# Layer-norm inverse roots split per batch, with their places in the first pass over the feed-forward blocks re-spaced

A Trainium2 kernel in raw Bass, reviewed for correctness before it was run.

## The reference

~~~python
import numpy as np
import jax
import jax.numpy as jnp
def _softmax(x, axis=-1):
    return jax.nn.softmax(x, axis=axis)
def _gelu(x):
    return jax.nn.gelu(x, approximate=True)
def _silu(x):
    return jax.nn.silu(x)
def _sigmoid(x):
    return jax.nn.sigmoid(x)
def _layernorm(x, axis=-1, eps=1e-05):
    m = jnp.mean(x, axis=axis, keepdims=True)
    v = jnp.var(x, axis=axis, keepdims=True)
    return (x - m) / jnp.sqrt(v + eps)
def _scatter_add(tgt, idx, src, axis=0):
    return tgt.at[idx].add(src)
def _segment_sum(src, seg, n):
    return jax.ops.segment_sum(src, seg, n)
kernel_name = 'mk_recurrent_d1_jaxref_r8_7a787b'
def setup_inputs(seed: int=0):
    np.random.seed(seed)
    _w = jnp.asarray
    def _L0_attn_setup():
        import jax, jax.numpy as jnp
        import numpy as np
        NUM_HEADS = 1
        LN_EPS = 1e-05
        key = jax.random.key(seed)
        ks = jax.random.split(key, 4)
        B, L, D = (8, 512, 128)
        x = jax.random.normal(ks[0], (B, L, D), dtype=jnp.float32)
        qkv_w = jax.random.normal(ks[1], (3 * D, D), dtype=jnp.float32) * np.float32(np.sqrt(1.0 / D))
        qkv_b = jnp.zeros((3 * D,), dtype=jnp.float32)
        proj_w = jax.random.normal(ks[2], (D, D), dtype=jnp.float32) * np.float32(np.sqrt(1.0 / D))
        proj_b = jnp.zeros((D,), dtype=jnp.float32)
        return {'x': x, 'norm_w': jnp.ones((D,), dtype=jnp.float32), 'norm_b': jnp.zeros((D,), dtype=jnp.float32), 'qkv_w': qkv_w, 'qkv_b': qkv_b, 'proj_w': proj_w, 'proj_b': proj_b}
    _L0_attn_in = _L0_attn_setup()
    def _L0_ffn_setup():
        import jax, jax.numpy as jnp
        import numpy as np
        TOP_K = 8
        key = jax.random.key(seed)
        ks = jax.random.split(key, 5)
        B, S, H = (2, 256, 128)
        E, F = (16, 352)
        return {'hidden_states': jax.random.normal(ks[0], (B, S, H), dtype=jnp.float32), 'router_w': jax.random.normal(ks[1], (E, H), dtype=jnp.float32) * (1.0 / np.sqrt(H)), 'gate_w': jax.random.normal(ks[2], (E, F, H), dtype=jnp.float32) * (1.0 / np.sqrt(H)), 'up_w': jax.random.normal(ks[3], (E, F, H), dtype=jnp.float32) * (1.0 / np.sqrt(H)), 'down_w': jax.random.normal(ks[4], (E, H, F), dtype=jnp.float32) * (1.0 / np.sqrt(F))}
    _L0_ffn_in = _L0_ffn_setup()
    _d = {'L0_attn_x': _L0_attn_in['x'], 'L0_attn_norm_w': _L0_attn_in['norm_w'], 'L0_attn_norm_b': _L0_attn_in['norm_b'], 'L0_attn_qkv_w': _L0_attn_in['qkv_w'], 'L0_attn_qkv_b': _L0_attn_in['qkv_b'], 'L0_attn_proj_w': _L0_attn_in['proj_w'], 'L0_attn_proj_b': _L0_attn_in['proj_b'], 'L0_ffn_router_w': _L0_ffn_in['router_w'], 'L0_ffn_gate_w': _L0_ffn_in['gate_w'], 'L0_ffn_up_w': _L0_ffn_in['up_w'], 'L0_ffn_down_w': _L0_ffn_in['down_w']}
    _x0 = _d['L0_attn_x']
    _d['L0_attn_x'] = jax.random.normal(jax.random.fold_in(jax.random.key(seed), 1), (4, 512, 128), dtype=_x0.dtype)
    del _x0
    return _d
def reference(L0_attn_x, L0_attn_norm_w, L0_attn_norm_b, L0_attn_qkv_w, L0_attn_qkv_b, L0_attn_proj_w, L0_attn_proj_b, L0_ffn_router_w, L0_ffn_gate_w, L0_ffn_up_w, L0_ffn_down_w):
    def _L0_attn_ref(x, norm_w, norm_b, qkv_w, qkv_b, proj_w, proj_b):
        import jax, jax.numpy as jnp
        import numpy as np
        NUM_HEADS = 1
        LN_EPS = 1e-05
        B, L, D = x.shape
        H = NUM_HEADS
        mu = jnp.mean(x, axis=-1, keepdims=True)
        var = jnp.mean(jnp.square(x - mu), axis=-1, keepdims=True)
        h = (x - mu) / jnp.sqrt(var + LN_EPS) * norm_w + norm_b
        qkv = h @ qkv_w.T + qkv_b
        qkv = qkv.reshape(B * H, L // H, 3, D)
        q, k, v = (qkv[..., 0, :], qkv[..., 1, :], qkv[..., 2, :])
        scale = np.float32(1.0 / np.sqrt(L // H))
        w = jax.nn.softmax(jnp.einsum('ncq,nck->nqk', q, k * scale), axis=2)
        a = jnp.einsum('nqk,nck->ncq', w, v)
        a = a.reshape(B, L, D)
        return a @ proj_w.T + proj_b + x
    def _L0_ffn_ref(hidden_states, router_w, gate_w, up_w, down_w):
        import jax, jax.numpy as jnp
        import numpy as np
        TOP_K = 8
        B, S, H = hidden_states.shape
        E = router_w.shape[0]
        x = hidden_states.reshape(-1, H)
        T = x.shape[0]
        logits = x @ router_w.T
        topk_vals, topk_idx = jax.lax.top_k(logits, TOP_K)
        topk_w = jax.nn.softmax(topk_vals, axis=-1)
        dense_w = jnp.zeros((T, E), dtype=x.dtype).at[jnp.arange(T)[:, None], topk_idx].add(topk_w)
        g = jnp.einsum('th,efh->etf', x, gate_w)
        u = jnp.einsum('th,efh->etf', x, up_w)
        h = jax.nn.silu(g) * u
        out_e = jnp.einsum('etf,ehf->eth', h, down_w)
        out = jnp.einsum('te,eth->th', dense_w, out_e)
        return out.reshape(B, S, H)
    x = L0_attn_x
    xn = _layernorm(x, axis=-1)
    s = _L0_attn_ref(xn, L0_attn_norm_w, L0_attn_norm_b, L0_attn_qkv_w, L0_attn_qkv_b, L0_attn_proj_w, L0_attn_proj_b)
    g = _silu(_L0_ffn_ref(xn, L0_ffn_router_w, L0_ffn_gate_w, L0_ffn_up_w, L0_ffn_down_w))
    x = x + s * g
    return x
_drawn_inputs = setup_inputs
def setup_inputs(seed=0):
    import zlib
    import numpy as np
    out = dict(_drawn_inputs(seed))
    spreads = {'L0_attn_norm_w': (1.0, 0.2),
     'L0_attn_norm_b': (0.0, 0.393),
     'L0_attn_qkv_b': (0.0, 0.351),
     'L0_attn_proj_b': (0.0, 0.561)}
    factors = {}
    for name, (base, spread) in spreads.items():
        noise = np.random.default_rng([zlib.crc32(name.encode()), seed]).standard_normal(out[name].shape)
        drawn = base * np.exp(spread * noise) if base else spread * noise
        out[name] = jnp.asarray(drawn.astype(out[name].dtype))
    for name, factor in factors.items():
        out[name] = (out[name] * factor).astype(out[name].dtype)
    return out
~~~

## The kernel before

This version passed the check below.

~~~python
from contextlib import ExitStack
import concourse.bass as bass
from concourse import mybir
F32 = mybir.dt.float32
F32R = mybir.dt.float32r
ALU = mybir.AluOpType
ACT = mybir.ActivationFunctionType
AX_X = mybir.AxisListType.X
P = 128
LN_EPS = 1e-5
TOP_K = 8
LAG = 4
G_RING = 2
U_RING = 4
S_RING = 3
H_RING = 4
ROUND_LAG = 2
CHUNK = 2
STAGES = 3
AHEAD = 4
NEG = -3.4028235e38
def block_pattern(n, per_expert):
    out, f = [], n * P
    while f < (n + 1) * P:
        e = f // per_expert
        end = min((e + 1) * per_expert, (n + 1) * P)
        out.append((e, f - n * P, end - n * P))
        f = end
    return out
def gated_block(nc, x, columns, rows, routerT, w_all, dense_dram, out):
    B, L, D = x.shape
    E = routerT.shape[1]
    NB = w_all.shape[1]
    FE = NB * P // E
    CH = L // P
    NCHUNK = NB // CHUNK
    SCALE = float(L) ** -0.5
    assert D == P and L == 512 and NB % CHUNK == 0 and E * CH <= P
    patterns, pattern_of = [], []
    for n in range(NB):
        cut = block_pattern(n, FE)
        if not patterns or patterns[-1] != cut:
            patterns.append(cut)
        pattern_of.append(len(patterns) - 1)
    last_block = [max(n for n in range(NB) if pattern_of[n] == q) for q in range(len(patterns))]
    SLOTS = 4
    assert len(patterns) % SLOTS == 0
    def loads(q):
        return 16 * sum(len(patterns[k]) for k in range(q % SLOTS, q + 1, SLOTS))
    def prev(n, depth):
        if n >= depth:
            return 0, n - depth
        return -1, max(m for m in range(NB) if m % depth == n % depth)
    with ExitStack() as ctx:
        def sb(name, shape, dt=F32):
            return ctx.enter_context(nc.sbuf_tensor(name, shape, dt))
        def sem(name):
            return ctx.enter_context(nc.semaphore(name))
        psum = ctx.enter_context(nc.psum_tensor("psum", [P, 8, 512], F32))
        gate_ps = [psum[:, r, :] for r in range(G_RING)]
        up_ps = [psum[:, G_RING + r, :] for r in range(U_RING)]
        ffn_ps = psum[:, 6, :]
        misc = psum[:, 7, :]
        bias_ps = up_ps[U_RING - 1]
        w_hi = sb("w_hi", [P, NB, 3, P], F32R)
        w_lo = sb("w_lo", [P, NB, 3, P], F32R)
        xT_hi = sb("xT_hi", [P, B * L], F32R)
        xT_lo = sb("xT_lo", [P, B * L], F32R)
        xn = sb("xn", [P, B * CH, D])
        route = sb("route", [P, SLOTS, L])
        s_buf = sb("s_buf", [P, S_RING, L])
        h_hi = sb("h_hi", [P, H_RING, L], F32R)
        h_lo = sb("h_lo", [P, H_RING, L], F32R)
        stage = sb("stage", [P, STAGES, CHUNK * 3 * P])
        tail = stage[:, :, :].rearrange("p s n -> p (s n)")
        assert STAGES * CHUNK * 3 * P >= 3 * L
        yT = tail[:, 0:L]
        o_sb = tail[:, L:2 * L].rearrange("p (j d) -> p j d", j=CH)
        x_again = tail[:, 2 * L:3 * L].rearrange("p (j d) -> p j d", j=CH)
        col_sb = sb("col_sb", [P, columns.shape[1]])
        wqkv_raw = col_sb[:, 0:3 * D]
        wqkT = col_sb[:, 0:2 * D]
        wv_n = col_sb[:, 3 * D:4 * D]
        proj_sb = col_sb[:, 4 * D:5 * D]
        nw_col, nb_col, bv_col = (col_sb[:, 5 * D + i:5 * D + i + 1] for i in range(3))
        row_sb = sb("row_sb", [P, rows.shape[1]])
        nw_bc, bk_bc, pb_bc = row_sb[:, 0:D], row_sb[:, 2 * D:3 * D], row_sb[:, 4 * D:5 * D]
        bq_row = row_sb[0:1, D:2 * D]
        nb_bc = sb("nb_bc", [P, P])
        bv_bc = sb("bv_bc", [P, P])
        ident = sb("ident", [P, P])
        bkL_row = sb("bkL_row", [1, D])
        r_row = sb("r_row", [1, D])
        rt_raw = sb("rt_raw", [P, E])
        rt_hi = sb("rt_hi", [P, E], F32R)
        rt_lo = sb("rt_lo", [P, E], F32R)
        stats = sb("stats", [P, CH, 6])
        mv = sb("mv", [P, B * CH, 2])
        ve = sb("ve", [P, B * CH])
        mhalf = sb("mhalf", [P, B * CH])
        rstd = sb("rstd", [P, B * CH])
        r2 = sb("r2", [P, B * CH])
        r2_cur = sb("r2_cur", [P, CH])
        sm = sb("sm", [P, 4])
        rsum = sb("rsum", [P, 2 * 3 * CH])
        scratch = sb("scratch", [P, 4 * 129 + 2 * 130 + P])
        z = scratch[:, 0:CH * 129].rearrange("p (j d) -> p j d", j=CH)
        x_cur = scratch[:, 0:L]
        mat_a = scratch[:, 516:516 + 129]
        mat_b = scratch[:, 646:646 + D]
        out_bias = scratch[:, 776:776 + D]
        NR = 3 * CH
        lg = scratch[:, 0:NR * E].rearrange("p (j e) -> p j e", e=E)
        lr = scratch[:, NR * E:2 * NR * E].rearrange("p (j e) -> p j e", e=E)
        ex = scratch[:, 2 * NR * E:3 * NR * E].rearrange("p (j e) -> p j e", e=E)
        dense = scratch[:, 3 * NR * E:4 * NR * E].rearrange("p (b e j) -> p b e j", e=E, j=CH)
        top8 = scratch[:, 4 * NR * E:4 * NR * E + NR * 8].rearrange("p (j k) -> p j k", k=8)
        denseT = scratch[0:E * CH, 0:3 * P]
        s_x = [sem(f"s_x{b}") for b in range(B)]
        s_const = sem("s_const")
        s_rtc = sem("s_rtc")
        s_wload = [sem(f"s_wload{i}") for i in range(STAGES)]
        s_whi, s_wlo_dve, s_wlo_pool = sem("s_whi"), sem("s_wlo_dve"), sem("s_wlo_pool")
        s_pattern = sem("s_pattern")
        s_route = [sem(f"s_route{i}") for i in range(SLOTS)]
        s_xagain, s_out = sem("s_xagain"), sem("s_out")
        s_ident = sem("s_ident")
        s_dve = sem("s_dve")
        s_pool = sem("s_pool")
        s_var, s_rstd, s_ln, s_r2 = sem("s_var"), sem("s_rstd"), sem("s_ln"), sem("s_r2")
        s_xpose, s_xhi, s_xlo = sem("s_xpose"), sem("s_xhi"), sem("s_xlo")
        s_rt = sem("s_rt")
        s_logit, s_lcopy, s_lmax, s_lexp = sem("s_logit"), sem("s_lcopy"), sem("s_lmax"), sem("s_lexp")
        s_dense, s_dT, s_dTcopy, s_dram = sem("s_dense"), sem("s_dT"), sem("s_dTcopy"), sem("s_dram")
        s_gate, s_up, s_down = sem("s_gate"), sem("s_up"), sem("s_down")
        s_silu, s_weighted, s_h, s_hhi, s_hlo = (sem("s_silu"), sem("s_weighted"), sem("s_h"), sem("s_hhi"),
                                                 sem("s_hlo"))
        s_nb, s_bias, s_attw = sem("s_nb"), sem("s_bias"), sem("s_attw")
        s_z, s_G, s_Gc, s_X, s_Xc, s_S = sem("s_z"), sem("s_G"), sem("s_Gc"), sem("s_X"), sem("s_Xc"), sem("s_S")
        s_smax, s_exp, s_w, s_M, s_Mc, s_P, s_Pc = (sem("s_smax"), sem("s_exp"), sem("s_w"), sem("s_M"),
                                                    sem("s_Mc"), sem("s_P"), sem("s_Pc"))
        s_obias = sem("s_obias")
        s_xcur, s_base, s_U, s_attn = sem("s_xcur"), sem("s_base"), sem("s_U"), sem("s_attn")
        s_y, s_yT, s_comb, s_res = sem("s_y"), sem("s_yT"), sem("s_comb"), sem("s_res")
        N_CONST = 2
        ATT0, ATT = 30, 10
        x_v = x.rearrange("b (p j) d -> b p j d", j=CH)
        out_v = out.rearrange("b (p j) d -> b p j d", j=CH)
        w_v = w_all.rearrange("p n k m -> p (n k m)")
        w_hi_v = w_hi[:, :, :, :].rearrange("p n k m -> p (n k m)")
        w_lo_v = w_lo[:, :, :, :].rearrange("p n k m -> p (n k m)")
        CW = CHUNK * 3 * P
        def by_pool(c):
            return c % 3 == 1
        def chunk_at(n):
            c = n // CHUNK + AHEAD - 1
            return c if n % CHUNK == 0 and AHEAD <= c < NCHUNK else -1
        def wait_split(eng, c):
            own = by_pool(c)
            eng.wait_ge(s_wlo_pool if own else s_wlo_dve, sum(by_pool(k) == own for k in range(c + 1)))
        def split_lo(eng, c):
            eng.wait_ge(s_whi, c + 1)
            eng.tensor_tensor(w_lo_v[:, c * CW:(c + 1) * CW], stage[:, c % STAGES, :],
                              w_hi_v[:, c * CW:(c + 1) * CW].bitcast(F32), ALU.subtract
                              ).then_inc(s_wlo_pool if by_pool(c) else s_wlo_dve, 1)
        def tile_cols(buf, t):
            return buf[:, bass.ds(t * L, L)]
        def store_dense(eng, first):
            eng.wait_ge(s_dTcopy, 1 if first else 2)
            lo, hi = (0, 1) if first else (1, B)
            dst = dense_dram.rearrange("(b e) (j p) -> (e j) b p", b=B, j=CH)[:, lo:hi, :]
            eng.dma_start(dst, denseT[:, 0:(hi - lo) * P].rearrange("q (b p) -> q b p", p=P)).then_inc(s_dram, 16)
        block = ctx.enter_context(nc.Block())
        @block.sync
        def _(sp):
            def load_weights(c):
                if c >= STAGES:
                    wait_split(sp, c - STAGES)
                sp.dma_start(stage[:, c % STAGES, :], w_v[:, c * CW:(c + 1) * CW]).then_inc(s_wload[c % STAGES], 16)
            def load_pattern(t, q, first):
                slot = q % SLOTS
                if q == (1 if first else 0):
                    sp.wait_ge(s_dram, 16 if first else 32)
                if q >= SLOTS:
                    sp.wait_ge(s_weighted, t * NB + last_block[q - SLOTS] + 1)
                elif not first:
                    sp.wait_ge(s_weighted, t * NB + (last_block[q - SLOTS + len(patterns)] + 1 - NB))
                for e, a, b in patterns[q]:
                    src = dense_dram[bass.ds(t * E + e, 1), :].broadcast_to([b - a, L])
                    sp.dma_start(route[a:b, slot, :], src).then_inc(s_route[slot], 16)
            sp.dma_start(xn[:, 0:CH, :], x_v[0]).then_inc(s_x[0], 16)
            load_weights(0)
            for b in range(1, B):
                if b < STAGES:
                    load_weights(b)
                sp.dma_start(xn[:, b * CH:(b + 1) * CH, :], x_v[b]).then_inc(s_x[b], 16)
            assert B >= STAGES
            for c in range(STAGES, AHEAD + 1):
                load_weights(c)
            store_dense(sp, True)
            load_weights(AHEAD + 1)
            for q in range(1, SLOTS):
                load_pattern(0, q, True)
            for n in range(NB):
                if n % CHUNK == 0 and n // CHUNK + AHEAD + 2 < NCHUNK:
                    load_weights(n // CHUNK + AHEAD + 2)
                for q in range(SLOTS, len(patterns)):
                    if last_block[q - SLOTS] == n:
                        load_pattern(0, q, True)
            with sp.Fori(1, B) as t:
                for q in range(len(patterns)):
                    load_pattern(t, q, False)
        @block.tensor
        def _(pe):
            def product(dst, lhi, llo, rhi, rlo, start, stop):
                nc.tensor.matmul(dst, lhi, rhi, start=start, stop=False)
                nc.tensor.matmul(dst, lhi, rlo, start=False, stop=False)
                return nc.tensor.matmul(dst, llo, rhi, start=False, stop=stop)
            def first_pattern():
                pe.wait_ge(s_dTcopy, 1)
                for j in range(CH):
                    last = nc.tensor.matmul(misc[:, j * P:(j + 1) * P],
                                            ident[0:E * CH, j:j + 1].broadcast_to([E * CH, P]), denseT[:, 0:P],
                                            start=True, stop=True)
                last.then_inc(s_pattern, 1)
            def gate_up(t, n, first):
                if first and n % CHUNK == 0:
                    wait_split(pe, n // CHUNK)
                xh, xl = tile_cols(xT_hi, t), tile_cols(xT_lo, t)
                dt, m = prev(n, G_RING)
                if not (first and dt < 0):
                    pe.wait_ge(s_silu, t * NB + (dt * NB + m + 1))
                product(gate_ps[n % G_RING], w_hi[:, n, 0, :], w_lo[:, n, 0, :], xh, xl, True, True).then_inc(s_gate, 1)
                if first and n == 1:
                    first_pattern()
                dt, m = prev(n, U_RING)
                if not (first and dt < 0):
                    pe.wait_ge(s_hlo, t * NB + (dt * NB + m + 1))
                product(up_ps[n % U_RING], w_hi[:, n, 1, :], w_lo[:, n, 1, :], xh, xl, True, True).then_inc(s_up, 1)
            def down(t, m, first):
                if m == 0 and not first:
                    pe.wait_ge(s_y, t)
                pe.wait_ge(s_hlo, t * NB + m + 1)
                product(ffn_ps, w_hi[:, m, 2, :], w_lo[:, m, 2, :], h_hi[:, m % H_RING, :], h_lo[:, m % H_RING, :],
                        m == 0, m == NB - 1).then_inc(s_down, 1)
            def transpose_x(b):
                pe.wait_ge(s_ln, b + 1)
                if b == 0:
                    pe.wait_ge(s_ident, 1)
                for j in range(CH):
                    last = nc.tensor.transpose(misc[:, j * P:(j + 1) * P], xn[:, b * CH + j, :], ident[:, :])
                last.then_inc(s_xpose, 1)
            def router(b):
                pe.wait_ge(s_xlo, b + 1)
                if b == 0:
                    pe.wait_ge(s_rt, 2)
                for j in range(CH):
                    c = slice((b * CH + j) * P, (b * CH + j + 1) * P)
                    last = product(misc[:, j * E:(j + 1) * E], xT_hi[:, c], xT_lo[:, c], rt_hi[:, :], rt_lo[:, :],
                                   True, True)
                last.then_inc(s_logit, 1)
            def dense_transpose(first):
                pe.wait_ge(s_dense, 1 if first else 2)
                for k in range(1 if first else B - 1):
                    last = nc.tensor.transpose(misc[0:E * CH, k * P:(k + 1) * P],
                                               dense[:, k, :, :].rearrange("p e j -> p (e j)"), ident[:, :])
                last.then_inc(s_dT, 1)
            def bias_products():
                pe.wait_ge(s_const, 16 * N_CONST)
                pe.wait_ge(s_nb, 1)
                nc.tensor.matmul(bias_ps[0:1, 0:2 * D], nb_col, wqkv_raw[:, 0:2 * D], start=True, stop=True)
                nc.tensor.matmul(bias_ps[:, 2 * D:3 * D], nb_bc[:, :], wqkv_raw[:, D:2 * D], start=True, stop=True)
                nc.tensor.matmul(bias_ps[:, 3 * D:4 * D], wqkv_raw[:, 2 * D:3 * D], nb_bc[:, :], start=True,
                                 stop=True).then_inc(s_bias, 1)
            def att_gram(t):
                pe.wait_ge(s_z, 2 * t + 2)
                for j in range(CH):
                    last = nc.tensor.matmul(misc[:, 0:D + 1], z[:, j, 0:D], z[:, j, 0:D + 1], start=(j == 0),
                                            stop=(j == CH - 1))
                last.then_inc(s_G, 1)
            def att_keys(t):
                pe.wait_ge(s_Gc, t + 1)
                nc.tensor.matmul(misc[:, 0:D], mat_a[:, 0:D], wqkT[:, D:2 * D], start=True, stop=True)
                nc.tensor.matmul(misc[0:1, D:2 * D], mat_a[:, D:D + 1], wqkT[:, D:2 * D], start=True,
                                 stop=True).then_inc(s_X, 1)
            def att_scores(t):
                pe.wait_ge(s_Xc, 2 * t + 2)
                nc.tensor.matmul(misc[:, 0:D], wqkT[:, 0:D], mat_b, start=True, stop=False)
                nc.tensor.matmul(misc[:, 0:D], bq_row, r_row[0:1, :], start=False,
                                 stop=True).then_inc(s_S, 1)
            def att_mix(t):
                pe.wait_ge(s_w, t + 1)
                nc.tensor.matmul(misc[:, 0:D], mat_a[:, 0:D], proj_sb[:, :], start=True, stop=True).then_inc(s_M, 1)
            def att_fold(t):
                pe.wait_ge(s_Mc, t + 1)
                nc.tensor.matmul(misc[:, 0:D], wv_n[:, :], mat_b, start=True, stop=True)
                nc.tensor.matmul(misc[:, D:2 * D], bv_bc[:, :], mat_b, start=True, stop=True).then_inc(s_P, 1)
            def att_out(t):
                pe.wait_ge(s_Pc, t + 1)
                pe.wait_ge(s_obias, t + 1)
                pe.wait_ge(s_xcur, t + 1)
                for j in range(CH):
                    last = nc.tensor.matmul(misc[:, j * D:(j + 1) * D], x_cur[:, j * P:(j + 1) * P], mat_a[:, 0:D],
                                            start=True, stop=True)
                last.then_inc(s_U, 1)
            def attention(t, n, n0):
                if n == n0:
                    att_gram(t)
                if n == n0 + 2:
                    att_keys(t)
                if n == n0 + 4:
                    att_scores(t)
                if n == n0 + 9:
                    att_mix(t)
                if n == n0 + 11:
                    att_fold(t)
                if n == n0 + 13:
                    att_out(t)
            def final_transpose(t1):
                pe.wait_ge(s_y, t1)
                pe.wait_ge(s_attn, t1)
                for j in range(CH):
                    last = nc.tensor.transpose(misc[:, j * P:(j + 1) * P], yT[:, j * P:(j + 1) * P], ident[:, :])
                last.then_inc(s_yT, 1)
            transpose_x(0)
            router(0)
            bias_products()
            for n in range(NB):
                if n == U_RING - 1:
                    pe.wait_ge(s_attw, 5)
                gate_up(0, n, True)
                if n >= LAG:
                    down(0, n - LAG, True)
                if n == 0:
                    pe.wait_ge(s_lcopy, 1)
                    dense_transpose(True)
                if n == 3:
                    pe.wait_ge(s_route[0], 16)
                if n in (8, 13):
                    pe.wait_ge(s_lcopy, n // 5 + 1)
                if n in (3, 8, 13):
                    transpose_x(n // 5 + 1)
                if n in (6, 11, 16):
                    router(n // 5)
                if n == 25:
                    pe.wait_ge(s_lcopy, B)
                    dense_transpose(False)
                if n == ATT0:
                    pe.wait_ge(s_dTcopy, 2)
                attention(0, n, ATT0)
            with pe.Fori(1, B) as t:
                for n in range(NB):
                    gate_up(t, n, False)
                    if n < LAG:
                        down(t - 1, NB + n - LAG, False)
                    else:
                        down(t, n - LAG, False)
                    if n == LAG + 1:
                        final_transpose(t)
                    if n == ATT:
                        pe.wait_ge(s_comb, t)
                    attention(t, n, ATT)
            for m in range(NB - LAG, NB):
                down(B - 1, m, False)
            final_transpose(B)
        @block.scalar
        def _(act):
            def split_hi(c):
                act.wait_ge(s_wload[c % STAGES], 16 * (c // STAGES + 1))
                nc.scalar.copy(w_hi_v[:, c * CW:(c + 1) * CW], stage[:, c % STAGES, :]).then_inc(s_whi, 1)
            def silu(t, n, first):
                dt, m = prev(n, S_RING)
                if not (first and dt < 0):
                    act.wait_ge(s_h, t * NB + (dt * NB + m + 1))
                act.wait_ge(s_gate, t * NB + n + 1)
                nc.scalar.activation(s_buf[:, n % S_RING, :], gate_ps[n % G_RING], ACT.Silu).then_inc(s_silu, 1)
            def round_h(t, m, first):
                dt, k = prev(m, H_RING)
                if not (first and dt < 0):
                    act.wait_ge(s_down, t * NB + (dt * NB + k + 1))
                act.wait_ge(s_h, t * NB + m + 1)
                nc.scalar.copy(h_hi[:, m % H_RING, :], up_ps[m % U_RING]).then_inc(s_hhi, 1)
            def round_x(b):
                act.wait_ge(s_xpose, b + 1)
                nc.scalar.copy(xT_hi[:, b * L:(b + 1) * L], misc).then_inc(s_xhi, 1)
            def router_exp(first):
                act.wait_ge(s_lmax, 1 if first else 2)
                k = CH if first else NR
                nc.scalar.activation(ex[:, 0:k, :], ex[:, 0:k, :], ACT.Exp).then_inc(s_lexp, 1)
            def copy_logits(b):
                k = max(b - 1, 0) * CH
                if b == 1:
                    act.wait_ge(s_dram, 16)
                act.wait_ge(s_logit, b + 1)
                nc.scalar.copy(lg[:, k:k + CH, :], misc[:, 0:CH * E].rearrange("p (j e) -> p j e", e=E)
                               ).then_inc(s_lcopy, 1)
            def copy_denseT(first):
                k = 1 if first else B - 1
                act.wait_ge(s_dT, 1 if first else 2)
                nc.scalar.copy(denseT[:, 0:k * P], misc[0:E * CH, 0:k * P]).then_inc(s_dTcopy, 1)
            def copy_pattern():
                act.wait_ge(s_pattern, 1)
                nc.scalar.copy(route[:, 0, :], misc).then_inc(s_route[0], 16)
            def att_copy_gram(t):
                act.wait_ge(s_G, t + 1)
                nc.scalar.copy(mat_a, misc[:, 0:D + 1]).then_inc(s_Gc, 1)
            def att_copy_mix(t):
                act.wait_ge(s_M, t + 1)
                nc.scalar.copy(mat_b, misc[:, 0:D]).then_inc(s_Mc, 1)
            def att_copy_fold(t):
                act.wait_ge(s_obias, t + 1)
                nc.scalar.copy(mat_a[:, 0:D], misc[:, 0:D]).then_inc(s_Pc, 1)
            def att_exp(t):
                act.wait_ge(s_smax, t + 1)
                nc.scalar.activation(mat_a[:, 0:D], misc[:, 0:D], ACT.Exp, bias=sm[:, 1:2], scale=SCALE,
                                     accum_out=sm[:, 2:3]).then_inc(s_exp, 1)
            def ffn_silu(t1):
                act.wait_ge(s_down, t1 * NB)
                nc.scalar.activation(yT, ffn_ps, ACT.Silu).then_inc(s_y, 1)
            def load_again(t):
                act.dma_start(x_again, x_v[bass.ds(t, 1)].rearrange("b p j d -> (b p) j d")).then_inc(s_xagain, 16)
            def store(t):
                act.wait_ge(s_res, t + 1)
                act.dma_start(out_v[bass.ds(t, 1)].rearrange("b p j d -> (b p) j d"), o_sb).then_inc(s_out, 16)
            def attention(t, n, n0):
                if n == n0 + 1:
                    att_copy_gram(t)
                if n == n0 + 6:
                    att_exp(t)
                if n == n0 + 10:
                    att_copy_mix(t)
                if n == n0 + 12:
                    att_copy_fold(t)
            act.dma_start(rt_raw[:, :], routerT).then_inc(s_rtc, 16)
            act.dma_start(col_sb[:, :], columns).then_inc(s_const, 16)
            act.dma_start(row_sb[:, :], rows.broadcast_to([P, rows.shape[1]])).then_inc(s_const, 16)
            nc.scalar.preload_act_table(ACT.Exp)
            split_hi(0)
            round_x(0)
            split_hi(1)
            copy_logits(0)
            split_hi(2)
            router_exp(True)
            silu(0, 0, True)
            copy_denseT(True)
            silu(0, 1, True)
            copy_pattern()
            split_hi(3)
            for n in range(NB):
                if n > 1:
                    silu(0, n, True)
                if n >= ROUND_LAG:
                    round_h(0, n - ROUND_LAG, True)
                c = chunk_at(n)
                if c >= 0:
                    split_hi(c)
                if n in (4, 9, 14):
                    round_x(n // 5 + 1)
                if n in (7, 12, 17):
                    copy_logits(n // 5)
                if n == 22:
                    router_exp(False)
                if n == 26:
                    copy_denseT(False)
                if n == 27:
                    store_dense(act, False)
                attention(0, n, ATT0)
            wait_split(act, NCHUNK - 1)
            wait_split(act, NCHUNK - 2)
            wait_split(act, NCHUNK - 3)
            load_again(0)
            with act.Fori(1, B) as t:
                for n in range(NB):
                    if n == LAG:
                        ffn_silu(t)
                    silu(t, n, False)
                    if n < ROUND_LAG:
                        round_h(t - 1, NB + n - ROUND_LAG, False)
                    else:
                        round_h(t, n - ROUND_LAG, False)
                    attention(t, n, ATT)
                    if n == LAG + 4:
                        store(t - 1)
                    if n == LAG + 9:
                        act.wait_ge(s_out, 16 * t)
                        load_again(t)
            for m in range(NB - ROUND_LAG, NB):
                round_h(B - 1, m, False)
            ffn_silu(B)
            store(B - 1)
            act.wait_ge(s_out, 16 * B)
        @block.gpsimd
        def _(pool):
            count = [0]
            def step(ins):
                count[0] += 1
                ins.then_inc(s_pool, 1)
                pool.wait_ge(s_pool, count[0])
            def weigh(t, n, first):
                q = pattern_of[n]
                if n == 0 or pattern_of[n - 1] != q:
                    all_loads = loads(len(patterns) - SLOTS + q % SLOTS)
                    pool.wait_ge(s_route[q % SLOTS], t * all_loads + loads(q))
                pool.wait_ge(s_silu, t * NB + n + 1)
                s = s_buf[:, n % S_RING, :]
                nc.gpsimd.tensor_tensor(s, s, route[:, q % SLOTS, :], ALU.mult).then_inc(s_weighted, 1)
            def inverse_root(b0, b1):
                c = slice(b0 * CH, b1 * CH)
                pool.wait_ge(s_var, b1)
                nc.gpsimd.tensor_tensor(rstd[:, c], ve[:, c], mhalf[:, c], ALU.pow).then_inc(s_rstd, b1 - b0)
            def second_root():
                pool.wait_ge(s_rstd, B)
                step(nc.gpsimd.tensor_tensor(r2[:, :], mv[:, :, 1], rstd[:, :], ALU.mult))
                step(nc.gpsimd.tensor_tensor(r2[:, :], r2[:, :], rstd[:, :], ALU.mult))
                step(nc.gpsimd.tensor_scalar(r2[:, :], r2[:, :], LN_EPS, None, ALU.add))
                nc.gpsimd.tensor_tensor(r2[:, :], r2[:, :], mhalf[:, :], ALU.pow).then_inc(s_r2, 1)
            step(nc.gpsimd.memset(ident[:, :], 0.0))
            nc.gpsimd.affine_select(out=ident[:, :], in_=ident[:, :], compare_op=ALU.not_equal, fill=1.0, base=0,
                                    pattern=[[-1, P]], channel_multiplier=1).then_inc(s_ident, 1)
            step(nc.gpsimd.memset(mhalf[:, :], -0.5))
            inverse_root(0, 1)
            inverse_root(1, 2)
            split_lo(pool, 1)
            pool.wait_ge(s_const, 16 * N_CONST)
            nc.gpsimd.tensor_tensor(wv_n, wv_n, nw_bc, ALU.mult).then_inc(s_attw, 1)
            for n in range(NB):
                c = chunk_at(n)
                weigh(0, n, True)
                if c >= 0 and by_pool(c):
                    split_lo(pool, c)
                if n == 4:
                    inverse_root(2, B)
                if n == 20:
                    second_root()
            with pool.Fori(1, B) as t:
                for n in range(NB):
                    weigh(t, n, False)
        @block.vector
        def _(dve):
            count = [0]
            def step(ins):
                count[0] += 1
                ins.then_inc(s_dve, 1)
                dve.wait_ge(s_dve, count[0])
            def ln_stats(b):
                dve.wait_ge(s_x[b], 16)
                for j in range(CH):
                    last = nc.vector.bn_stats(stats[:, j, :], xn[:, b * CH + j, :])
                step(last)
                for j in range(CH):
                    last = nc.vector.bn_aggr(mv[:, b * CH + j, :], stats[:, j, :])
                step(last)
                c = slice(b * CH, (b + 1) * CH)
                nc.vector.tensor_scalar(ve[:, c], mv[:, c, 1], LN_EPS, None, ALU.add).then_inc(s_var, 1)
            def ln_apply(b):
                dve.wait_ge(s_rstd, b + 1)
                for j in range(b * CH, (b + 1) * CH):
                    last = nc.vector.tensor_scalar(xn[:, j, :], xn[:, j, :], mv[:, j, 0:1], rstd[:, j:j + 1],
                                                   ALU.subtract, ALU.mult)
                last.then_inc(s_ln, 1)
            def split_x(b):
                dve.wait_ge(s_xhi, b + 1)
                c = slice(b * L, (b + 1) * L)
                nc.vector.tensor_tensor(xT_lo[:, c], misc, xT_hi[:, c].bitcast(F32), ALU.subtract).then_inc(s_xlo, 1)
            def pick_top(k0, k):
                for j in range(k0, k0 + k):
                    last = nc.vector.max(top8[:, j, :], lg[:, j, :])
                step(last)
                for j in range(k0, k0 + k):
                    last = nc.vector.match_replace(lr[:, j, :], top8[:, j, :], lg[:, j, :], NEG)
                step(last)
            def shift_logits(k):
                nc.vector.tensor_tensor(ex[:, 0:k, :], lg[:, 0:k, :], top8[:, 0:k, 0:1].broadcast_to([P, k, E]),
                                        ALU.subtract).then_inc(s_lmax, 1)
            def dense_weights(first):
                k = CH if first else NR
                step(nc.vector.tensor_tensor(lr[:, 0:k, :], lr[:, 0:k, :], lg[:, 0:k, :], ALU.not_equal))
                dve.wait_ge(s_lexp, 1 if first else 2)
                step(nc.vector.tensor_tensor(ex[:, 0:k, :], ex[:, 0:k, :], lr[:, 0:k, :], ALU.mult))
                step(nc.vector.tensor_reduce(rsum[:, 0:k], ex[:, 0:k, :], AX_X, ALU.add))
                step(nc.vector.reciprocal(rsum[:, NR:NR + k], rsum[:, 0:k]))
                for b in range(k // CH):
                    j = slice(b * CH, (b + 1) * CH)
                    last = nc.vector.tensor_tensor(
                        dense[:, b, :, :].rearrange("p e j -> p j e"), ex[:, j, :],
                        rsum[:, NR + b * CH:NR + (b + 1) * CH].unsqueeze(2).broadcast_to([P, CH, E]), ALU.mult)
                last.then_inc(s_dense, 1)
            def hidden(t, n):
                dve.wait_ge(s_up, t * NB + n + 1)
                dve.wait_ge(s_weighted, t * NB + n + 1)
                nc.vector.tensor_tensor(up_ps[n % U_RING], s_buf[:, n % S_RING, :], up_ps[n % U_RING],
                                        ALU.mult).then_inc(s_h, 1)
            def split_h(t, m):
                dve.wait_ge(s_hhi, t * NB + m + 1)
                nc.vector.tensor_tensor(h_lo[:, m % H_RING, :], up_ps[m % U_RING], h_hi[:, m % H_RING, :].bitcast(F32),
                                        ALU.subtract).then_inc(s_hlo, 1)
            def spread_norm_b():
                dve.wait_ge(s_const, 16 * N_CONST)
                step(nc.vector.memset(nb_bc[:, :], 1.0))
                nc.vector.tensor_scalar(nb_bc[:, :], nb_bc[:, :], nb_col, None, ALU.mult).then_inc(s_nb, 1)
            def fold_norm():
                dve.wait_ge(s_bias, 1)
                nc.vector.tensor_scalar(wqkT, wqkT, nw_col, None, ALU.mult).then_inc(s_attw, 1)
                step(nc.vector.tensor_tensor(bkL_row[:, :], bias_ps[0:1, D:2 * D], bk_bc[0:1, :], ALU.add))
                step(nc.vector.tensor_scalar(bkL_row[:, :], bkL_row[:, :], float(L), None, ALU.mult))
                nc.vector.tensor_tensor(bq_row, bias_ps[0:1, 0:D], bq_row, ALU.add).then_inc(s_attw, 1)
                nc.vector.tensor_tensor(bk_bc, bias_ps[:, 2 * D:3 * D], bk_bc, ALU.add).then_inc(s_attw, 1)
                nc.vector.tensor_scalar(bv_bc[:, :], bias_ps[:, 3 * D:4 * D], bv_col, None, ALU.add).then_inc(s_attw, 1)
            def att_copy_keys(t):
                dve.wait_ge(s_X, t + 1)
                nc.vector.scalar_tensor_tensor(out=mat_b, in0=bk_bc, scalar=mat_a[:, D:D + 1],
                                               in1=misc[:, 0:D], op0=ALU.mult, op1=ALU.add).then_inc(s_Xc, 1)
                nc.vector.tensor_tensor(r_row[:, :], misc[0:1, D:2 * D], bkL_row[:, :], ALU.add).then_inc(s_Xc, 1)
            def att_max(t, t2):
                dve.wait_ge(s_S, t + 1)
                nc.vector.tensor_reduce(sm[:, 0:1], misc[:, 0:D], AX_X, ALU.max).then_inc(s_dve, 1)
                dve.wait_ge(s_dve, t2 + 2)
                nc.vector.tensor_scalar(sm[:, 1:2], sm[:, 0:1], -SCALE, None, ALU.mult).then_inc(s_smax, 1)
            def att_normalise(t, t2):
                dve.wait_ge(s_exp, t + 1)
                nc.vector.reciprocal(sm[:, 3:4], sm[:, 2:3]).then_inc(s_dve, 1)
                dve.wait_ge(s_dve, t2 + 3)
                nc.vector.tensor_scalar(mat_a[:, 0:D], mat_a[:, 0:D], sm[:, 3:4], None, ALU.mult).then_inc(s_w, 1)
            def att_bias(t):
                dve.wait_ge(s_P, t + 1)
                nc.vector.tensor_tensor(out_bias, misc[:, D:2 * D], pb_bc, ALU.add).then_inc(s_obias, 1)
                v = xn[:, bass.ds(t * CH, CH), :]
                dve.wait_ge(s_obias, t + 1)
                nc.vector.tensor_tensor(v, v, out_bias.unsqueeze(1).broadcast_to([P, CH, D]),
                                        ALU.add).then_inc(s_base, 1)
            def att_finish(t):
                dve.wait_ge(s_U, t + 1)
                dve.wait_ge(s_base, t + 1)
                for j in range(CH):
                    v = xn[:, bass.ds(t * CH + j, 1), :].rearrange("p o d -> p (o d)")
                    last = nc.vector.scalar_tensor_tensor(out=v, in0=misc[:, j * D:(j + 1) * D],
                                                          scalar=r2_cur[:, j:j + 1], in1=v, op0=ALU.mult, op1=ALU.add)
                last.then_inc(s_attn, 1)
            def make_z(t, t2):
                nc.vector.tensor_copy(r2_cur[:, :], r2[:, bass.ds(t * CH, CH)]).then_inc(s_dve, 1)
                nc.vector.memset(z[:, :, D:D + 1], 1.0).then_inc(s_z, 1)
                dve.wait_ge(s_dve, t2 + 1)
                nc.vector.tensor_tensor(z[:, :, 0:D], xn[:, bass.ds(t * CH, CH), :],
                                        r2_cur[:, :].unsqueeze(2).broadcast_to([P, CH, D]), ALU.mult).then_inc(s_z, 1)
            def make_x_cur(t):
                nc.vector.tensor_tensor(x_cur, tile_cols(xT_hi, t).bitcast(F32), tile_cols(xT_lo, t).bitcast(F32),
                                        ALU.add).then_inc(s_xcur, 1)
            def attention(t, t3, n, n0):
                if n == n0 - 2:
                    make_z(t, t3)
                if n == n0 + 1:
                    dve.wait_ge(s_G, t + 1)
                    make_x_cur(t)
                if n == n0 + 2:
                    att_copy_keys(t)
                if n == n0 + 4:
                    att_max(t, t3)
                if n == n0 + 7:
                    att_normalise(t, t3)
                if n == n0 + 11:
                    att_bias(t)
                if n == n0 + 13:
                    att_finish(t)
            def combine(t):
                dve.wait_ge(s_yT, t + 1)
                dve.wait_ge(s_xagain, 16 * t + 16)
                nc.vector.tensor_tensor(o_sb, misc.rearrange("p (j d) -> p j d", j=CH),
                                        xn[:, bass.ds(t * CH, CH), :], ALU.mult).then_inc(s_comb, 1)
                dve.wait_ge(s_comb, t + 1)
                nc.vector.tensor_tensor(o_sb, o_sb, x_again, ALU.add).then_inc(s_res, 1)
            dve.wait_ge(s_rtc, 16)
            nc.vector.tensor_copy(rt_hi[:, :], rt_raw[:, :]).then_inc(s_rt, 1)
            dve.wait_ge(s_rt, 1)
            nc.vector.tensor_tensor(rt_lo[:, :], rt_raw[:, :], rt_hi[:, :].bitcast(F32),
                                    ALU.subtract).then_inc(s_rt, 1)
            ln_stats(0)
            ln_apply(0)
            split_lo(dve, 0)
            spread_norm_b()
            split_x(0)
            ln_stats(1)
            dve.wait_ge(s_lcopy, 1)
            pick_top(0, CH)
            shift_logits(CH)
            dense_weights(True)
            fold_norm()
            ln_apply(1)
            split_lo(dve, 2)
            ln_stats(2)
            for n in range(NB):
                c = chunk_at(n)
                if n >= ROUND_LAG:
                    split_h(0, n - ROUND_LAG)
                hidden(0, n)
                if c >= 0 and not by_pool(c):
                    split_lo(dve, c)
                if n == 2:
                    split_lo(dve, 3)
                if n == 3:
                    ln_stats(3)
                if n in (5, 7):
                    ln_apply(n // 2)
                if n in (4, 9, 14):
                    split_x(n // 5 + 1)
                if n == 18:
                    dve.wait_ge(s_lcopy, B)
                if n in (18, 19, 20):
                    pick_top((n - 18) * CH, CH)
                if n == 20:
                    shift_logits(NR)
                if n == 23:
                    dense_weights(False)
                if n == ATT0 - 2:
                    dve.wait_ge(s_r2, 1)
                    dve.wait_ge(s_dram, 32)
                attention(0, count[0], n, ATT0)
            base = count[0]
            with dve.Fori(1, B) as t:
                for n in range(NB):
                    if n < ROUND_LAG:
                        split_h(t - 1, NB + n - ROUND_LAG)
                    else:
                        split_h(t, n - ROUND_LAG)
                    hidden(t, n)
                    if n == LAG + 1:
                        combine(t - 1)
                    attention(t, t * 3 + base, n, ATT)
            for m in range(NB - ROUND_LAG, NB):
                split_h(B - 1, m)
            combine(B - 1)
def kernel(L0_attn_x, L0_attn_norm_w, L0_attn_norm_b, L0_attn_qkv_w, L0_attn_qkv_b, L0_attn_proj_w, L0_attn_proj_b,
           L0_ffn_router_w, L0_ffn_gate_w, L0_ffn_up_w, L0_ffn_down_w):
    import numpy as np
    import concourse.bacc as bacc
    from concourse.bass_utils import run_bass_kernel_spmd
    x = np.asarray(L0_attn_x)
    B, L, D = x.shape
    qkv_w = np.asarray(L0_attn_qkv_w)
    E, F, H = L0_ffn_gate_w.shape
    NB = E * F // P
    gate = np.asarray(L0_ffn_gate_w).reshape(NB, P, H).transpose(2, 0, 1)
    up = np.asarray(L0_ffn_up_w).reshape(NB, P, H).transpose(2, 0, 1)
    down = np.asarray(L0_ffn_down_w).transpose(0, 2, 1).reshape(NB, P, H).transpose(1, 0, 2)
    norm_w, norm_b, qkv_b, proj_b = (np.asarray(v) for v in (L0_attn_norm_w, L0_attn_norm_b, L0_attn_qkv_b,
                                                             L0_attn_proj_b))
    arrays = {
        "x": x,
        "columns": np.concatenate([qkv_w.T, qkv_w[2 * D:], np.asarray(L0_attn_proj_w).T, norm_w[:, None],
                                   norm_b[:, None], qkv_b[2 * D:, None]], axis=1),
        "rows": np.concatenate([norm_w, qkv_b, proj_b])[None, :],
        "routerT": np.asarray(L0_ffn_router_w).T, "w_all": np.stack([gate, up, down], axis=2),
    }
    arrays = {k: np.ascontiguousarray(v) for k, v in arrays.items()}
    nc = bacc.Bacc("TRN2", target_bir_lowering=False, num_devices=1)
    args = [nc.dram_tensor(k, v.shape, F32, kind="ExternalInput").ap() for k, v in arrays.items()]
    dense = nc.dram_tensor("dense_w", (B * E, L), F32, kind="Internal").ap()
    out = nc.dram_tensor("out", (B, L, D), F32, kind="ExternalOutput").ap()
    gated_block(nc, *args, dense, out)
    r = run_bass_kernel_spmd(nc, [arrays], core_ids=[0])
    return r.results[0]["out"]
~~~

## The change

The two Pool helpers that compute the inverse standard deviations now each handle one batch at a time, so that no single Pool call carries several batches between two `weigh` steps. `inverse_root(b)` runs at blocks 4 and 6 for the last two batches, and `second_root(b)` is spread over blocks 5, 11, 17 and 23. VectorE applies the third and fourth normalisations at blocks 5 and 8. It waits for all `B` second roots before the first attention step.

~~~diff
--- before.py
+++ after.py
@@ -503,36 +503,37 @@
                     pool.wait_ge(s_route[q % SLOTS], t * all_loads + loads(q))
                 pool.wait_ge(s_silu, t * NB + n + 1)
                 s = s_buf[:, n % S_RING, :]
                 nc.gpsimd.tensor_tensor(s, s, route[:, q % SLOTS, :], ALU.mult).then_inc(s_weighted, 1)
-            def inverse_root(b0, b1):
-                c = slice(b0 * CH, b1 * CH)
-                pool.wait_ge(s_var, b1)
-                nc.gpsimd.tensor_tensor(rstd[:, c], ve[:, c], mhalf[:, c], ALU.pow).then_inc(s_rstd, b1 - b0)
-            def second_root():
-                pool.wait_ge(s_rstd, B)
-                step(nc.gpsimd.tensor_tensor(r2[:, :], mv[:, :, 1], rstd[:, :], ALU.mult))
-                step(nc.gpsimd.tensor_tensor(r2[:, :], r2[:, :], rstd[:, :], ALU.mult))
-                step(nc.gpsimd.tensor_scalar(r2[:, :], r2[:, :], LN_EPS, None, ALU.add))
-                nc.gpsimd.tensor_tensor(r2[:, :], r2[:, :], mhalf[:, :], ALU.pow).then_inc(s_r2, 1)
+            def inverse_root(b):
+                c = slice(b * CH, (b + 1) * CH)
+                pool.wait_ge(s_var, b + 1)
+                nc.gpsimd.tensor_tensor(rstd[:, c], ve[:, c], mhalf[:, c], ALU.pow).then_inc(s_rstd, 1)
+            def second_root(b):
+                c = slice(b * CH, (b + 1) * CH)
+                pool.wait_ge(s_rstd, b + 1)
+                step(nc.gpsimd.tensor_tensor(r2[:, c], mv[:, c, 1], rstd[:, c], ALU.mult))
+                step(nc.gpsimd.tensor_tensor(r2[:, c], r2[:, c], rstd[:, c], ALU.mult))
+                step(nc.gpsimd.tensor_scalar(r2[:, c], r2[:, c], LN_EPS, None, ALU.add))
+                nc.gpsimd.tensor_tensor(r2[:, c], r2[:, c], mhalf[:, c], ALU.pow).then_inc(s_r2, 1)
             step(nc.gpsimd.memset(ident[:, :], 0.0))
             nc.gpsimd.affine_select(out=ident[:, :], in_=ident[:, :], compare_op=ALU.not_equal, fill=1.0, base=0,
                                     pattern=[[-1, P]], channel_multiplier=1).then_inc(s_ident, 1)
             step(nc.gpsimd.memset(mhalf[:, :], -0.5))
-            inverse_root(0, 1)
-            inverse_root(1, 2)
+            inverse_root(0)
+            inverse_root(1)
             split_lo(pool, 1)
             pool.wait_ge(s_const, 16 * N_CONST)
             nc.gpsimd.tensor_tensor(wv_n, wv_n, nw_bc, ALU.mult).then_inc(s_attw, 1)
             for n in range(NB):
                 c = chunk_at(n)
                 weigh(0, n, True)
                 if c >= 0 and by_pool(c):
                     split_lo(pool, c)
-                if n == 4:
-                    inverse_root(2, B)
-                if n == 20:
-                    second_root()
+                if n in (4, 6):
+                    inverse_root(n // 2)
+                if n in (5, 11, 17, 23):
+                    second_root(n // 6)
             with pool.Fori(1, B) as t:
                 for n in range(NB):
                     weigh(t, n, False)
         @block.vector
@@ -697,10 +698,10 @@
                 if n == 2:
                     split_lo(dve, 3)
                 if n == 3:
                     ln_stats(3)
-                if n in (5, 7):
-                    ln_apply(n // 2)
+                if n in (5, 8):
+                    ln_apply(n // 4 + 1)
                 if n in (4, 9, 14):
                     split_x(n // 5 + 1)
                 if n == 18:
                     dve.wait_ge(s_lcopy, B)
@@ -710,9 +711,9 @@
                     shift_logits(NR)
                 if n == 23:
                     dense_weights(False)
                 if n == ATT0 - 2:
-                    dve.wait_ge(s_r2, 1)
+                    dve.wait_ge(s_r2, B)
                     dve.wait_ge(s_dram, 32)
                 attention(0, count[0], n, ATT0)
             base = count[0]
             with dve.Fori(1, B) as t:
~~~

## The check

The check is the build for the chip, then a run in the instruction-level simulator with its race detector on. The run must end, and the outputs must be finite and agree with the reference within bounds. The ways it can end:

A. it passes
B. a data race: two accesses to the same memory (SBUF, PSUM or DRAM) that nothing orders, a PSUM bank conflict among them
C. a semaphore race: a wait that different increments can meet, or an increment or clear that is not ordered with a wait and can change what the wait sees
D. deadlock or hang: instructions wait on each other for ever, whether the build finds the cycle, the simulator stops, or the run times out
E. NaN or inf turns up in an output or on the way
F. wrong values: finite, but they differ from the reference by more than the check allows
G. a read of memory that was never written or still holds another tile's data, or an access out of bounds
H. the build refuses the kernel: no space, an operand or instruction that the hardware rules do not allow, or a check of the builder such as low-precision accumulation
I. the chip stops the program with an error

## The review, before the run

B = 4, CH = 4, NB = 16·352/128 = 44. The change touches `rstd`, `r2`, `s_rstd`, `s_r2` and the VectorE place of one `ln_apply`.

**Index arithmetic.**
- `n in (4, 6)` with `n // 2` gives batches 2 and 3. Batches 0 and 1 are done before the loop.
- `n in (5, 11, 17, 23)` with `n // 6` gives 0, 1, 2, 3.
- `n in (5, 8)` with `n // 4 + 1` gives 2 and 3.
- Every batch occurs once in each list, in ascending order.

**`s_rstd`.** Pool is the only incrementer, one per `inverse_root`, in batch order, total 4. `ln_apply(b)` and `second_root(b)` both wait for `b + 1`, which is exactly the increment of that batch's write. When `second_root(0)` runs the value may already be 3. Those increments come in order from one engine, so the wait still proves batch 0.

**`s_var`.** VectorE increments it after `step` on `bn_aggr`, so the wait for `b + 1` covers `mv` as well as `ve`. `second_root(b)` reads `mv[:, c, 1]` after Pool has already passed that wait in `inverse_root(b)`.

**`mv` overlap.** `second_root(0)` at Pool block 5 may overlap `ln_stats(3)`: `weigh(0, 5)` only proves silu 5, hence `s_h` ≥ 3. The reads lie in rows 0–3 of `mv` and the writes in rows 12–15, so they are disjoint. `ve` and `rstd` were already shared this way by adjacent slices.

**`r2`.** Each in-place step on `r2[:, c]` is followed by a wait on `s_pool`, with `count` rising through 2 + 12 steps. The final `pow` follows the third step's wait and increments `s_r2`. The reader `make_z` runs at block ATT0 − 2 = 28, after `dve.wait_ge(s_r2, B)`. A wait left at 1 would have exposed batches 1 to 3, but it was raised. Later trips read `r2` without rewriting it.

**Deadlock, VectorE against Pool.**
- VectorE block 5 waits `s_rstd` ≥ 3, given by Pool after `weigh(0, 4)`. `hidden(0, 5)` ahead of it already needs `weigh(0, 5)`.
- VectorE block 8 waits for 4, given after `weigh(0, 6)`, again already implied.
- Pool block 6 waits `s_var` ≥ 4 from VectorE block 3. Of Pool's work that block needs nothing past `weigh(0, 3)`, and it needs the load of x[3], which SP queues early.
- `second_root(3)` at block 23 precedes `weigh(0, 28)`, which VectorE needs before its `s_r2` wait.

**Deadlock, PE.** `transpose_x(2)` at PE block 8 needs `ln_apply(2)` from VectorE block 5. `transpose_x(3)` at PE block 13 needs `ln_apply(3)`, now at VectorE block 8. That block needs up-block 8, issued before PE 13. Up-block 13 itself waits `s_hlo` ≥ 10, so VectorE is already at block 11. `round_x` and `split_x` at blocks 9 and 14 come after the transposes as before.

**PSUM.** Bank 7 (`misc`) keeps its order. No user of it moved and the waits on `s_lcopy` are the same.

**Shapes and rules.** `mv[:, c, 1]` is [128, 4] with step 2, the form VectorE already uses for `ve`. Pool does `pow` on [128, 4] in the old `inverse_root(0, 1)`. No Pool operand lies in PSUM.

**Same-engine Pool hazards.** The Trainium skill (GPSIMD Engine Reference) says consecutive Pool instructions need a semaphore when one reads what another core wrote. All dependent pairs here have one.

**Numerics.** The formula `(var·rstd² + eps)^-0.5` is the same, element by element.

The place deserving least trust is the final `s_r2` wait together with the spread `second_root` calls. The count of four matches on both sides.

A 95%, B 1.5%, C 1%, D 1%, E 0.3%, F 0.5%, G 0.4%, H 0.2%, I 0.1%.

Forecast: A

## The result

The version passed the check.

## Which parts matter

Each of these was run through the same check:

- the change without its part at lines 714 to 714 (from `dve.wait_ge(s_r2, 1)`) of the kernel before: passed the check

## Why

The change cuts two Pool helpers into one call per batch. It holds because every consumer's count follows from the order of calls on one engine.

**`rstd`.** Pool runs `inverse_root` for batches 0 and 1 before the loop, then for 2 and 3 at blocks 4 and 6. Each call ends in `.then_inc(s_rstd, 1)`. The `pow` waits `pool.wait_ge(s_var, b + 1)`, and VectorE gives that only after the `step` on `bn_aggr`. `ln_apply(b)` waits `s_rstd` for `b + 1`, the increment of that batch's own write.

**`mv` shared by two engines.** `second_root(0)` at Pool block 5 may run beside `ln_stats(3)` on VectorE. It reads rows 0–3 of `mv`, and VectorE writes rows 12–15. Had the whole-tensor operands `mv[:, :, 1]` and `rstd[:, :]` stayed in a call at block 5 under the wait for `b + 1`, Pool would have read `rstd` of batch 3 before its `inverse_root` at block 6 (not run).

**`r2`.** The three `step` calls are each followed by a wait on `s_pool`, whose target rises from 3 to 14 over the first pass. Nothing in the `Fori` uses that counter.

**The `s_r2` wait.** The version with `dve.wait_ge(s_r2, 1)` kept also passed, so the raised count is not what carries the result.
- With one, the wait covers batch 0, and `make_z(0, …)` reads only columns 0–3 of `r2`.
- In the same VectorE block, `hidden(0, 28)` comes first and waits `s_weighted` for 29.
- Pool's `weigh(0, 28)` stands after `second_root(3)`, which runs at block 23. The 29th increment therefore follows the issue of all four roots on Pool's queue.
- In later trips `make_z` runs at block 8, after `hidden(t, 8)` has waited `s_weighted` for `44 t + 9`. Pool reaches that only after its whole first pass.

That the detector accepts this path through `s_weighted` is inferred from the passing run; no message shows it. The wait for `B` states the dependence directly and costs no correctness, since four increments do arrive.

**Deadlock.** On VectorE, `ln_apply(3)` in block 8 stands after `hidden(0, 8)` and before `hidden(0, 9)`. On Pool, `inverse_root(3)` stands after `weigh(0, 6)`, and `hidden(0, 8)` has already required `weigh(0, 8)`. VectorE therefore waits for work that Pool has already issued.

There is slack, but it is finite. If `inverse_root(3)` stood after `weigh(0, 12)`, that `weigh` would need silu 12. With `S_RING = 3`, silu 12 needs `s_h` at 10, which is `hidden(0, 9)`, behind VectorE's wait. That would hang (not run).

The same count gives an outer bound for `second_root(3)` under the wait for `B`. After `weigh(0, 32)` it would need `s_h` at 30, which is `hidden(0, 29)`, behind the wait in block 28 (not run). PE stops it one block sooner: `att_gram(0)` in PE block 30 waits for `s_z` from `make_z`, which stands behind that same wait, so the gate product of block 31, and with it `weigh(0, 31)`, would not come either (not run).

**Transposes.** PE's `transpose_x(3)` at block 13 waits for `ln_apply(3)`, and VectorE issues that in block 8. No user of `misc` moved.

The runs do not test the other parts of the change separately. They also do not say whether the new spacing is faster.

## On a chip

The Trainium skill's GPSIMD Engine Reference says consecutive Pool instructions are not a barrier between the Q7 cores; here each `r2` step works on the same partitions as the step before and is followed by an `s_pool` wait, so the code does not lean on that barrier. Nothing shown says how closely the chip's Pool `pow` agrees with the simulator's.

## The review in hindsight

The forecast was right. The deciding steps were the matching of `s_rstd` to batch order and the check that each Pool producer precedes a `weigh` VectorE needs anyway.

One claim is wrong: "A wait left at 1 would have exposed batches 1 to 3, but it was raised." The run with the wait left at 1 passed. The claim took `s_r2` to be the only order between Pool's roots and `make_z`. The review's own deadlock list held the answer: "`second_root(3)` at block 23 precedes `weigh(0, 28)`, which VectorE needs before its `s_r2` wait." Read as an ordering fact, that line shows that `s_weighted` already covers all four batches. The first `make_z` also reads only batch 0.

For the same reason, naming the `s_r2` wait as the place of least trust put the weight on a redundant count.

## What to carry to other kernels

When one producer call is split into several, recount each semaphore's increments, check that each wait names the call whose data it guards, and narrow every operand to the slice that call owns. Before calling a wait count essential, look for another semaphore the consumer has already waited on that the same engine raises on a compute instruction later in its program; here such a path made the old count pass. For a producer moved later, count the ring depth for an outer bound on the block at which it can still run before its consumer's wait stops it, then follow the waits of every engine on the way, since one of them may stop it sooner.
